# A change to a kernel

A Trainium2 kernel in Tile for eight cores. Each change is traced through the code before it is run; then its result is given, and at the end why.

## The inputs

From the reference program:

~~~python
kernel_name = 'mk_sandwich_d1_jaxref_r4_e4b3e1'
~~~

The reference program's inputs, by name, type and shape, before any split over the cores:

~~~text
L0_attn_x: bfloat16 [8, 512, 256]
L0_attn_W_qkv: bfloat16 [768, 256]
L0_attn_W_o: bfloat16 [256, 256]
L0_attn_W_LTM: bfloat16 [16, 16, 16]
L0_attn_V_gs: bfloat16 [16]
L0_attn_V_T0: bfloat16 [16]
L0_attn_beta_tau: bfloat16 [16]
L0_attn_beta_gm: bfloat16 [16]
L0_attn_C_ch: bfloat16 [16]
L0_attn_gamma: bfloat16 [16]
L0_attn_alpha_ppd: bfloat16 [1]
L0_attn_IC_threshold: bfloat16 [1]
L0_ffn_W_fc: bfloat16 [1024, 256]
L0_ffn_W_proj: bfloat16 [256, 1024]
~~~

## The kernel

This version passes the check below.

~~~python
import ml_dtypes
import numpy as np
from concourse import mybir
from concourse.replica_groups import CoreAddress, get_dma_mask_from_physical, logical_to_physical_core_id
F32, F16, BF16 = mybir.dt.float32, mybir.dt.float16, mybir.dt.bfloat16
ALU = mybir.AluOpType
ACT = mybir.ActivationFunctionType
EPS = 1e-5
SCALE = 256.0
def input_shard_spec():
    eight = ("core_a", "core_b", "hbm")
    return {"L0_attn_x": (eight, None, None), "L0_ffn_W_fc": (eight, None), "L0_ffn_W_proj": (None, eight)}
def _spike_thresholds(beta=0.9, threshold=1.0, steps=5):
    f = np.float32
    def count(y):
        mem, n = f(0), 0
        for _ in range(steps):
            reset = f(1.0) if mem - f(threshold) > 0 else f(0.0)
            mem = f(f(f(beta) * mem) + y) - f(reset * f(threshold))
            n += int(mem - f(threshold) > 0)
        return n
    res = []
    for k in range(1, steps + 1):
        lo, hi = f(0), f(4)
        while True:
            mid = f((np.float64(lo) + np.float64(hi)) / 2)
            if mid <= lo or mid >= hi:
                break
            if count(mid) >= k:
                hi = mid
            else:
                lo = mid
        res.append(float(lo))
    return res
def _constants():
    p = np.arange(128)
    eye = np.eye(128)
    blk = (p[:, None] // 16 == p[None, :] // 16).astype(np.float64)
    perm = np.zeros((128, 128))
    perm[p, (p % 16) * 8 + p // 16] = 1
    ind = (p[:, None] % 16 == np.arange(16)[None, :]).astype(np.float64)
    mh = (p[:, None] // 16 == np.arange(8)[None, :]).astype(np.float64)
    sel = np.zeros((128, 4, 128))
    for g in range(2):
        sel[g * 8 + p % 8, g, p] = 1
        sel[g * 8 + p // 16, 2 + g, p] = 1
    cb = np.concatenate([eye, eye - blk / 16, blk / 16, perm, ind, mh], 1)
    dl, h = np.meshgrid(np.arange(4), np.arange(8), indexing="ij")
    me = ((p[:, None, None] // 8 % 4 == dl) & (p[:, None, None] % 8 == h)).reshape(128, 32)
    ch = np.concatenate([eye, np.repeat(me, 16, axis=1), mh], 1)
    cen = (np.eye(256) - 1 / 256).reshape(2, 128, 256).transpose(1, 0, 2).reshape(128, 512)
    return (cb.astype(ml_dtypes.bfloat16), sel[:16].reshape(16, 512).astype(ml_dtypes.bfloat16),
            ch.astype(np.float16), cen.astype(np.float16))
def kernel(tc, ins, outs):
    nc = tc.nc
    x_in, out = ins["L0_attn_x"], outs[0]
    theta = _spike_thresholds()
    cb_np, sel_np, ch_np, cen_np = _constants()
    cb_d = nc.inline_tensor(cb_np, name="const_bf")
    sel_d = nc.inline_tensor(sel_np, name="const_sel")
    ch_d = nc.inline_tensor(ch_np, name="const_fp")
    cen_d = nc.inline_tensor(cen_np, name="const_cen")
    v, s, pe, gp = nc.vector, nc.scalar, nc.tensor, nc.gpsimd
    E = mybir.EngineType
    with (
        tc.sbuf_pool(name="res", bufs=1) as res,
        tc.sbuf_pool(name="wk", bufs=3) as wk,
        tc.sbuf_pool(name="w2", bufs=2) as w2,
        tc.sbuf_pool(name="w4", bufs=4) as w4,
    ):
      with (
        tc.psum_pool(name="pev", bufs=2) as pev,
        tc.psum_pool(name="pp", bufs=2) as pp,
        tc.psum_pool(name="ps", bufs=1) as ps,
        tc.psum_pool(name="py", bufs=1) as py,
      ):
        s.preload_act_table_set("natural_log_exp_and_others")
        def T(shape, dt, name):
            return res.tile(shape, dt, name=name)
        def bank(name="sm", dt=F32, shape=None):
            pool = {"sm": ps, "P": pp, "y": py, "ev": pev}[name]
            return pool.tile([128] + list(shape or [512]), dt, name=name)
        def ev():
            return pev.tile([128, 2, 512], F32, name="ev")
        zz = T([128, 512], BF16, "zz")
        v.memset(zz[:], 0.0)
        xb = T([128, 4, 256], BF16, "xb")
        xv = x_in[:, :, :].rearrange("o (c j) d -> c (o j) d", j=4)
        wqkv = T([128, 6, 256], BF16, "wqkv")
        wqv = ins["L0_attn_W_qkv"][:, :].rearrange("(b p) d -> p b d", p=128)
        cb = T([128, cb_np.shape[1]], BF16, "cb")
        selt = T([16, 512], BF16, "selt")
        ch = T([128, ch_np.shape[1]], F16, "ch")
        cen = T([128, 2, 256], F16, "cen")
        wn = T([128, 2, 16], BF16, "wn")
        pr = [T([16, 4], BF16, f"pr{i}") for i in range(2)]
        wo = T([128, 2, 256], BF16, "wo")
        wfl = T([128, 4, 128], BF16, "wfl")
        def param(eng, i):
            n = ["V_gs", "V_T0", "beta_tau", "C_ch", "beta_gm", "gamma", "alpha_ppd", "IC_threshold"][i]
            src = ins["L0_attn_" + n][:].rearrange("(h o) -> h o", o=1)
            eng.dma_start(out=pr[i // 4][:, i % 4 : i % 4 + 1], in_=src if i < 6 else src.broadcast_to([16, 1]))
        nc.sync.dma_start(out=xb[:, 0:2], in_=xv[:, 0:2])
        s.dma_start(out=xb[:, 2:4], in_=xv[:, 2:4])
        gp.dma_start(out=wn[:], in_=ins["L0_attn_W_LTM"][:, :, :].rearrange("(g h) d e -> (h d) g e", g=2))
        nc.sync.dma_start(out=wqkv[:, 2:6], in_=wqv[:, 2:6])
        param(gp, 2)
        param(s, 0)
        nc.sync.dma_start(out=cb[:], in_=cb_d[:, :])
        param(gp, 3)
        param(s, 1)
        nc.sync.dma_start(out=selt[:], in_=sel_d[:, :])
        nc.sync.dma_start(out=ch[:], in_=ch_d[:, :])
        param(gp, 4)
        param(gp, 5)
        nc.sync.dma_start(out=wqkv[:, 0:2], in_=wqv[:, 0:2])
        param(nc.sync, 6)
        param(nc.sync, 7)
        nc.sync.dma_start(out=wfl[:, 0:2], in_=ins["L0_ffn_W_fc"][:, :].rearrange("p (b d) -> p b d", b=2))
        nc.sync.dma_start(out=wfl[:, 2:4], in_=ins["L0_ffn_W_proj"][:, :].rearrange("(b p) d -> p b d", p=128))
        nc.sync.dma_start(out=wo[:], in_=ins["L0_attn_W_o"][:, :].rearrange("(b p) d -> p b d", p=128))
        nc.sync.dma_start(out=cen[:], in_=cen_d[:, :].rearrange("p (k d) -> p k d", k=2))
        identb, mcen, j16, permc, ind, mhb = (
            cb[:, 0:128], cb[:, 128:256], cb[:, 256:384], cb[:, 384:512], cb[:, 512:528], cb[:, 528:536])
        sel = selt[:].rearrange("p (q m) -> p q m", q=4)
        identh, mexp, mhh = ch[:, 0:128], ch[:, 128:640], ch[:, 640:648]
        XR = T([128, 4, 2, 4, 4, 4, 8], F16, "XR")
        S = T([128, 8, 514], F16, "S")
        rd = T([128, 4, 2, 16], F16, "rd")
        rp = T([128, 5, 2, 16], F32, "rp")
        rc4 = T([128, 2, 4, 4, 128], F32, "rc4")
        every = [T([128, 7, 256], BF16, f"every{j}") for j in range(4)]
        mine = [T([128, 256], BF16, f"mine{j}") for j in range(4)]
        wfp = T([128, 4, 128], F16, "wfp")
        wfT8 = T([128, 8, 512], F16, "wfT8")
        cc_ctx = tc.collective(replica_groups=[list(range(8))], shared_outs=[e[:] for e in every] + [wfT8[:]], sems=5)
        cc = cc_ctx.__enter__()
        order = tc.manual_schedule(engines={E.PE, E.DVE, E.Activation, E.Pool})
        order.__enter__()
        for e in every:
            gp.memset(e[:].rearrange("p r d -> p (r d)").bitcast(mybir.dt.uint32), 0)
        gp.memset(S[:, :, 0:1], 0.0)
        gp.memset(rd[:, 3], 1.0)
        gp.memset(rp[:, 0], 1.0)
        def rstd_of(var, name, n, eps=EPS, scale=1.0):
            t = w2.tile([128, n], F32, name="ln_" + name)
            s.activation(t[:], var, ACT.Ln, bias=eps, scale=scale)
            r = w2.tile([128, n], F32, name="rs_" + name)
            s.activation(r[:], t[:], ACT.Exp, scale=-0.5)
            return r
        def warm(n):
            w = ev()
            for _ in range(n):
                pe.matmul(w[:, 0], zz[:, 0:128], zz[:], start=True, stop=True)
        warm(9)
        st1 = T([128, 4, 6], F32, "st1")
        mv1 = T([128, 4, 2], F32, "mv1")
        rs1 = [None, None]
        for h in range(2):
            for j in (2 * h, 2 * h + 1):
                v.bn_stats(st1[:, j, :], xb[:, j, :])
            for j in (2 * h, 2 * h + 1):
                v.bn_aggr(mv1[:, j, :], st1[:, j, :])
            rs1[h] = rstd_of(mv1[:, 2 * h : 2 * h + 2, 1], "l1", 2)
        wqT = T([128, 2, 256], F16, "wqT")
        wkT = T([128, 2, 256], F16, "wkT")
        wvT = T([128, 2, 2, 16, 8], F16, "wvT")
        tk = bank(shape=[2, 256])
        for kt in range(2):
            for g in range(2):
                pe.matmul(tk[:, kt, g * 128 : (g + 1) * 128], wqkv[:, 2 + g, kt * 128 : (kt + 1) * 128], mcen, start=True, stop=True)
        s.copy(wkT[:], tk[:])
        bd = T([128, 2, 8, 16], BF16, "bd")
        for g in range(2):
            gp.tensor_tensor(
                bd[:, g], mhb.unsqueeze(2).broadcast_to([128, 8, 16]), wn[:, g].unsqueeze(1).broadcast_to([128, 8, 16]), op=ALU.mult)
        gp.memset(XR[:].rearrange("p j g q l m h -> p (j g q l m h)").bitcast(mybir.dt.uint32), 0)
        xn = T([128, 4, 256], F16, "xn")
        xnT = T([128, 2, 4, 128], F16, "xnT")
        tps = []
        for h in range(2):
            tps.append(bank("P", F16, [2, 2, 128]))
            for j in (2 * h, 2 * h + 1):
                v.tensor_scalar(xn[:, j, :], xb[:, j, :], mv1[:, j, 0:1], rs1[h][:, j % 2 : j % 2 + 1], op0=ALU.subtract, op1=ALU.mult)
                for kt in range(2):
                    pe.transpose(tps[h][:, kt, j % 2, :], xn[:, j, kt * 128 : (kt + 1) * 128], identh)
            s.copy(xnT[:, :, 2 * h : 2 * h + 2, :], tps[h][:])
            if h == 0:
                tv = bank("ev", BF16, [4, 128])
                for kt in range(2):
                    for g in range(2):
                        pe.transpose(tv[:, kt * 2 + g, :], wqkv[:, 4 + g, kt * 128 : (kt + 1) * 128], identb)
        s.copy(wvT[:].rearrange("p k g d h -> p (k g) d h"), tv[:].rearrange("p k (h d) -> p k d h", h=8))
        nm1 = T([128, 4], F32, "nm1")
        def per_head(dst, t):
            for i in range(4):
                pe.matmul(dst[:, i // 2, (i % 2) * 8 : (i % 2) * 8 + 4], sel[:, i, :], t[:], start=True, stop=True)
        pv_ps = bank(shape=[6, 16])
        pe.matmul(pv_ps[:, 0:2, :], permc, wn[:], start=True, stop=True)
        for g in range(2):
            pe.matmul(pv_ps[:, 2 + g, :], bd[:, g].rearrange("p h e -> p (h e)"), ind, start=True, stop=True)
        per_head(pv_ps[:, 4:6, :], pr[0])
        pvs = T([128, 6, 16], F32, "pvs")
        v.tensor_copy(pvs[:, 0:4], pv_ps[:, 0:4])
        v.tensor_copy(pvs[:, 4:6].rearrange("p a (b i) -> p a b i", i=8)[:, :, :, 0:4], pv_ps[:, 4:6].rearrange("p a (b i) -> p a b i", i=8)[:, :, :, 0:4])
        pv = pvs[:, 0:4, :]
        prm = pvs[:, 4:6, :].rearrange("p a (b i) -> p (a b) i", i=8)
        def project(lhs, t):
            for kt in range(2):
                pe.matmul(t, lhs(kt), xnT[:, kt].rearrange("p j c -> p (j c)"), start=kt == 0, stop=kt == 1)
        q16 = [T([128, 512], F16, f"q16_{g}") for g in range(2)]
        k16 = [T([128, 512], F16, f"k16_{g}") for g in range(2)]
        v16 = [T([128, 512], F16, f"v16_{g}") for g in range(2)]
        qz = [T([128, 4, 128], F16, f"qz_{g}") for g in range(2)]
        ksq = [T([128, 512], BF16, f"ksq_{g}") for g in range(2)]
        kps = [None, None]
        def k_proj(g):
            kps[g] = bank("y")
            project(lambda kt: wkT[:, kt, g * 128 : (g + 1) * 128], kps[g][:])
            s.activation(ksq[g][:], kps[g][:], ACT.Square)
        def v_proj(g, name):
            vp = bank(name)
            project(lambda kt: wvT[:, kt, g].rearrange("p d h -> p (d h)"), vp[:])
            return vp
        def q_proj(g, name):
            qp = bank(name)
            project(lambda kt: wqT[:, kt, g * 128 : (g + 1) * 128], qp[:])
            s.copy(q16[g][:], qp[:])
        def q_zero(g):
            gp.tensor_copy(qz[g][:].rearrange("p j c -> p (j c)"), q16[g][:])
            gp.memset(qz[g][:, :, 0:1], 0.0)
        def k_var(g, name):
            kv = bank(name)
            pe.matmul(kv[:], j16, ksq[g][:], start=True, stop=True)
            kl = w2.tile([128, 512], F32, name="kl")
            s.activation(kl[:], kv[:], ACT.Ln, bias=EPS)
            return kl
        def k_exp(kl):
            s.activation(kl[:], kl[:], ACT.Exp, scale=-0.5)
        def k_norm(g, kl):
            v.tensor_tensor(k16[g][:], kps[g][:], kl[:], op=ALU.mult)
        def b16(ap):
            return ap.broadcast_to([128, 4, 16])
        def b2(i):
            return prm[:, 2:4, i : i + 1].broadcast_to([128, 2, 16])
        def bb(i):
            return prb[:, :, i : i + 1].broadcast_to([128, 2, 16])
        k_proj(0)
        dv = T([128, 4, 1], F32, "dv")
        v.tensor_tensor(dv[:], prm[:, :, 0:1], prm[:, :, 1:2], op=ALU.subtract)
        V4 = T([128, 4, 16], F32, "V4")
        v.tensor_tensor(V4[:], pv, b16(dv[:]), op=ALU.add)
        ab = T([128, 4, 16], F32, "ab")
        v.scalar_tensor_tensor(ab[:], V4[:], -1.0, V4[:], op0=ALU.mult, op1=ALU.max)
        s.activation(ab[:], ab[:], ACT.Exp, scale=-1.0)
        s.activation(ab[:], ab[:], ACT.Ln, bias=1.0)
        nbt = T([128, 4, 1], F32, "nbt")
        v.reciprocal(nbt[:], prm[:, :, 3:4])
        v.scalar_tensor_tensor(nbt[:], prm[:, :, 2:3], -1.0, nbt[:], op0=ALU.mult, op1=ALU.mult)
        wB = T([128, 2, 16], F16, "wB")
        XW = T([128, 2, 16, 8], F16, "XW")
        gp.tensor_scalar(wB[:], pv[:, 2:4, :], SCALE, None, op0=ALU.mult)
        gp.tensor_tensor(
            XW[:].rearrange("p g d h -> p (g d) h"), wB[:].rearrange("p g d -> p (g d)").unsqueeze(2).broadcast_to([128, 32, 8]),
            mhh.unsqueeze(1).broadcast_to([128, 32, 8]), op=ALU.mult)
        gp.tensor_scalar(nm1[:], mv1[:, :, 0], -1.0, None, op0=ALU.mult)
        vp0 = v_proj(0, "P")
        tq = bank(dt=BF16, shape=[2, 256])
        for kt in range(2):
            for g in range(2):
                pe.transpose(tq[:, kt, g * 128 : (g + 1) * 128], wqkv[:, g, kt * 128 : (kt + 1) * 128], identb)
        v.tensor_copy(v16[0][:], vp0[:])
        v.tensor_copy(wqT[:], tq[:])
        kl0 = k_var(0, "P")
        sp = T([128, 4, 16], F32, "sp")
        v.scalar_tensor_tensor(sp[:], V4[:], 0.0, ab[:], op0=ALU.max, op1=ALU.add)
        lnr = T([128, 4, 16], F32, "lnr")
        v.tensor_tensor(lnr[:], sp[:], b16(nbt[:]), op=ALU.mult)
        for j in range(3):
            s.activation(rd[:, j], lnr[:, 0:2], ACT.Exp, scale=float(3 - j))
        k_exp(kl0)
        XE = T([128, 2, 4, 32, 16], F16, "XE")
        def build_xe(g, a, b):
            m = slice(a * 8, b * 8)
            n = (b - a) * 8
            v.tensor_tensor(
                XE[:, g, :, m],
                mexp.rearrange("p (m e) -> p m e", e=16)[:, m].unsqueeze(1).broadcast_to([128, 4, n, 16]),
                rd[:, :, g].unsqueeze(2).broadcast_to([128, 4, n, 16]),
                op=ALU.mult,
            )
        pb_ps = bank(shape=[2, 16])
        per_head(pb_ps, pr[1])
        prb = T([128, 2, 4], F32, "prb")
        v.tensor_copy(prb[:], pb_ps[:, 1].rearrange("p (b i) -> p b i", i=8)[:, :, 0:4])
        warm(3)
        sg = T([128, 2, 16], F32, "sg")
        v.tensor_tensor(sg[:], V4[:, 2:4], sp[:, 2:4], op=ALU.subtract)
        th = T([128, 2, 16], F32, "th")
        v.tensor_tensor(th[:], sp[:, 2:4], b2(2), op=ALU.mult)
        v.tensor_tensor(th[:], th[:], bb(3), op=ALU.subtract)
        build_xe(0, 0, 1)
        v.tensor_tensor(th[:], th[:], bb(2), op=ALU.mult)
        v.tensor_single_scalar(th[:], th[:], 30.0, op=ALU.min)
        s.activation(rp[:, 4], lnr[:, 2:4], ACT.Exp, scale=4.0)
        s.activation(sg[:], sg[:], ACT.Exp)
        s.activation(th[:], th[:], ACT.Exp, scale=2.0)
        for w in (1, 2, 3):
            s.activation(rp[:, w], lnr[:, 2:4], ACT.Exp, scale=float(w))
        def build_rc4(g, dl):
            src = rp[:, 4, g].rearrange("p (q l) -> p q l", l=4)[:, :, dl : dl + 1].broadcast_to([128, 4, 128])
            if g == 0:
                gp.tensor_copy(rc4[:, g, dl], src)
            else:
                s.copy(rc4[:, g, dl], src)
            gp.memset(rc4[:, g, dl, :, 0:1], 0.0)
        for dl in range(4):
            build_rc4(0, dl)
        k_norm(0, kl0)
        build_xe(0, 1, 4)
        y16 = [T([128, 512], F16, f"y16_{g}") for g in range(2)]
        ys, ves, Us, Gs, rs_, qks = [None] * 2, {}, {}, {}, {}, {}
        def expand(u):
            g, dl = divmod(u, 4)
            ves[u] = wk.tile([128, 4, 512], F16, name="ve")
            Us[u] = wk.tile([128, 4, 512], F16, name="U")
            for i in range(2):
                e = ev()
                for j in range(4):
                    for q in (2 * i, 2 * i + 1):
                        pe.matmul(
                            e[:, q % 2, j * 128 : (j + 1) * 128],
                            XE[q * 32 : (q + 1) * 32, g, j, dl * 8 : (dl + 1) * 8].rearrange("p h e -> p (h e)"),
                            v16[g][q * 32 : (q + 1) * 32, j * 128 : (j + 1) * 128],
                            start=True, stop=True)
                s.copy(ves[u][:, 2 * i : 2 * i + 2, :], e[:])
        def outer(u, i, eng):
            pair = slice(2 * i, 2 * i + 2)
            eng.tensor_tensor(
                Us[u][:, pair, :], ves[u][:, pair, :], k16[u // 4][:].unsqueeze(1).broadcast_to([128, 2, 512]), op=ALU.mult)
        def state_mm(u):
            P = bank("P")
            for j in range(4):
                pe.matmul(P[:].rearrange("p (q c) -> p q c", q=4), identh, Us[u][:, :, j * 128 : (j + 1) * 128], start=j == 0, stop=j == 3)
            return P
        def scan(u, P):
            g, dl = divmod(u, 4)
            v.tensor_tensor_scan(S[:, u, 1:513], rc4[:, g, dl].rearrange("p q c -> p (q c)"), P[:], 0.0, op0=ALU.mult, op1=ALU.add)
        def query(u):
            g = u // 4
            G = Gs[u] = wk.tile([128, 4, 4, 128], F16, name="G")
            v.tensor_tensor(
                G[:], S[:, u, 0:512].rearrange("p (q c) -> p q c", q=4).unsqueeze(2).broadcast_to([128, 4, 4, 128]),
                qz[g][:].unsqueeze(1).broadcast_to([128, 4, 4, 128]), op=ALU.mult)
        def lag_qk(g, l, eng):
            n = (4 - l) * 128
            qk = qks[g, l] = wk.tile([128, 512], F16, name="qk")
            eng.tensor_tensor(qk[:, 0:n], q16[g][:, l * 128 : 512], k16[g][:, 0:n], op=ALU.mult)
        def lag_z(g, l):
            n = (4 - l) * 128
            z = bank()
            pe.matmul(z[:, 0:n], XB[:, l, g].rearrange("p d h -> p (d h)"), qks[g, l][:, 0:n], start=True, stop=True)
            z16 = wk.tile([128, 512], F16, name="z16")
            s.copy(z16[:, 0:n], z[:, 0:n])
            rs_[g, l] = z16
        def lag_r(g, l):
            n = (4 - l) * 128
            r16 = wk.tile([128, 512], F16, name="r16")
            v.tensor_tensor(r16[:, 0:n], rs_[g, l][:, 0:n], v16[g][:, 0:n], op=ALU.mult)
            rs_[g, l] = r16
        def lag_acc(g, l):
            pe.matmul(ys[g][:, l * 128 : 512], identh, rs_[g, l][:, 0 : 512 - l * 128], start=False, stop=False, skip_group_check=True)
        def open_y(g):
            ys[g] = bank("y")
            pe.matmul(ys[g][:], XW[:, g].rearrange("p d h -> p (d h)"), q16[g][:], start=True, stop=False, skip_group_check=True)
        def readout(u):
            g, dl = divmod(u, 4)
            for j in range(4):
                for q in range(4):
                    pe.matmul(
                        ys[g][q * 32 : (q + 1) * 32, j * 128 : (j + 1) * 128],
                        XR[:, j, g, q, dl].rearrange("p m h -> p (m h)"),
                        Gs[u][:, q, j, :], start=False, stop=dl == 3, skip_group_check=True)
        expand(0)
        warm(3)
        q_proj(0, "P")
        q_zero(0)
        k_proj(1)
        expand(1)
        vp1 = v_proj(1, "sm")
        outer(0, 0, v)
        gb = T([128, 2, 1], F32, "gb")
        v.scalar_tensor_tensor(gb[:], prb[:, :, 0:1], SCALE, prb[:, :, 1:2], op0=ALU.mult, op1=ALU.mult)
        cf = T([128, 2, 16], F32, "cf")
        v.tensor_tensor(cf[:], sp[:, 2:4], sg[:], op=ALU.mult)
        v.tensor_scalar_add(th[:], th[:], 1.0)
        v.reciprocal(th[:], th[:])
        outer(0, 1, v)
        v.tensor_scalar(th[:], th[:], -2.0, 1.0, op0=ALU.mult, op1=ALU.add)
        v.tensor_tensor(cf[:], cf[:], gb[:].broadcast_to([128, 2, 16]), op=ALU.mult)
        v.tensor_tensor(cf[:], cf[:], th[:], op=ALU.mult)
        CR = T([128, 5, 2, 16], F32, "CR")
        v.tensor_tensor(CR[:], rp[:], cf[:].unsqueeze(1).broadcast_to([128, 5, 2, 16]), op=ALU.mult)
        XB = T([128, 4, 2, 16, 8], F16, "XB")
        gp.tensor_tensor(
            XB[:].rearrange("p l g d h -> p (l g d) h"),
            CR[:, 0:4].rearrange("p l g d -> p (l g d)").unsqueeze(2).broadcast_to([128, 128, 8]),
            mhh.unsqueeze(1).broadcast_to([128, 128, 8]), op=ALU.mult)
        def build_xr():
            v.tensor_tensor(
                XR[:].rearrange("p j g q l m h -> p (j g q) (l m) h")[:, :, 0:16:5, :],
                CR[:, 1:5].rearrange("p w g (q l) -> p (w g q) l", l=4).unsqueeze(3).broadcast_to([128, 32, 4, 8]),
                mhh.unsqueeze(1).unsqueeze(1).broadcast_to([128, 32, 4, 8]), op=ALU.mult)
        woT = T([128, 2, 256], F16, "woT")
        wop = T([128, 4, 16, 8], F16, "wop")
        def wo_t():
            to = bank(shape=[2, 256])
            for g in range(2):
                for b in range(2):
                    pe.matmul(to[:, g, :], wop[:, b * 2 + g].rearrange("p d h -> p (d h)"), cen[:, b, :], start=b == 0, stop=b == 1)
            s.copy(woT[:], to[:])
        def ffn_weights():
            tf = bank(dt=BF16, shape=[4, 128])
            for b in range(4):
                pe.transpose(tf[:, b, :], wfl[:, b, :], identb)
            s.copy(wfp[:], tf[:])
            inc = cc.remote_dma_broadcast_einops(
                wfT8[:], wfp[:].rearrange("p b f -> p (b f)"), remote_sem=cc.sems[4], repeat="R p f -> S p R f")
            cc.wait_inc(cc.sems[4], inc, acquire=[wfT8[:]])
        z_at = {1: [(0, 0)], 2: [(0, 1)], 3: [(0, 2), (0, 3)], 4: [(1, 0), (1, 3)], 5: [(1, 1), (1, 2)]}
        Ps = {0: state_mm(0)}
        s.copy(v16[1][:], vp1[:])
        expand(2)
        kl1 = k_var(1, "sm")
        outer(1, 0, v)
        for u in range(8):
            if u < 7:
                if u == 0:
                    outer(1, 1, v)
                Ps[u + 1] = state_mm(u + 1)
            if u > 0:
                for gl in z_at.get(u - 2, ()):
                    lag_acc(*gl)
            if u == 1:
                k_exp(kl1)
                k_norm(1, kl1)
            scan(u, Ps[u])
            if u == 0:
                build_xe(1, 0, 1)
            if u < 6:
                outer(u + 2, 0, gp)
                outer(u + 2, 1, v)
            for gl in z_at.get(u - 1, ()):
                lag_r(*gl)
            query(u)
            if u == 0:
                build_xr()
                build_xe(1, 1, 4)
            if u == 1:
                open_y(0)
            if 1 <= u <= 4:
                readout(u - 1)
            if u < 5:
                expand(u + 3)
            for gl in z_at.get(u, ()):
                lag_z(*gl)
            for gl in z_at.get(u + 1, ()):
                lag_qk(*gl, gp)
            if u == 0:
                q_proj(1, "sm")
            if u == 1:
                q_zero(1)
                ffn_weights()
            if 2 <= u < 6:
                build_rc4(1, u - 2)
            if u == 4:
                gp.tensor_copy(wop[:], wo[:].rearrange("p b (g h d) -> p (b g) d h", g=2, h=8))
            if u == 5:
                s.activation(y16[0][:], ys[0][:], ACT.Copy, scale=1.0 / SCALE)
                wo_t()
                open_y(1)
                readout(4)
            if u == 6:
                readout(5)
            if u == 7:
                readout(6)
        readout(7)
        for h in range(2):
            s.activation(y16[1][:, h * 256 : (h + 1) * 256], ys[1][:, h * 256 : (h + 1) * 256], ACT.Copy, scale=1.0 / SCALE)
        order.__exit__(None, None, None)
      with (
        tc.psum_pool(name="pa", bufs=4) as pa,
        tc.psum_pool(name="ph", bufs=2) as ph,
        tc.psum_pool(name="pb", bufs=2) as pb,
      ):
        order = tc.manual_schedule(engines={E.PE})
        order.__enter__()
        w8 = wfT8[:].rearrange("p r (b f) -> p r b f", b=4)
        st = [{} for _ in range(4)]
        def sumsq(src, name, bias=None):
            a = w4.tile([128, 1], F32, name="ss" + name)
            junk = w4.tile([128, 256], F16, name="junk")
            s.activation(junk[:], src, ACT.Square, bias=0.0 if bias is None else bias, accum_out=a[:])
            return a
        def t0(j):
            op = st[j]["op"] = pa.tile([128, 256], F32, name="pa")[:]
            for g in range(2):
                pe.matmul(op, y16[g][:, j * 128 : (j + 1) * 128], woT[:, g, :], start=g == 0, stop=g == 1)
            st[j]["rs"] = rstd_of(sumsq(op, "a")[:], f"a{j}", 1, scale=1 / 256)
        def t1(j):
            x2 = st[j]["x2"] = w4.tile([128, 256], F32, name="x2")
            v.scalar_tensor_tensor(x2[:], st[j]["op"], st[j]["rs"][:], xb[:, j, :], op0=ALU.mult, op1=ALU.add)
            st[j]["rsb"] = rstd_of(sumsq(x2[:], "b", nm1[:, j : j + 1])[:], f"b{j}", 1, scale=1 / 256)
        def t2(j):
            xf = w4.tile([128, 256], F16, name="xf")
            tp = pb.tile([128, 2, 128], F16, name="pb")
            v.tensor_scalar(xf[:], st[j]["x2"][:], mv1[:, j, 0:1], st[j]["rsb"][:], op0=ALU.subtract, op1=ALU.mult)
            for kt in range(2):
                pe.transpose(tp[:, kt, :], xf[:, kt * 128 : (kt + 1) * 128], identh)
            xfT = st[j]["xfT"] = w4.tile([128, 2, 128], F16, name="xfT")
            v.tensor_copy(xfT[:], tp[:])
        def t3(j):
            h16 = st[j]["h16"] = w4.tile([128, 8, 128], F16, name="h16")
            hr = w4.tile([128, 8, 128], F16, name="hr")
            for half in range(2):
                hp = ph.tile([128, 4, 128], F32, name="ph")
                sl = slice(4 * half, 4 * half + 4)
                for f in range(4):
                    for kt in range(2):
                        pe.matmul(hp[:, f, :], w8[:, 4 * half + f, kt, :], st[j]["xfT"][:, kt, :], start=kt == 0, stop=kt == 1)
                s.activation(hr[:, sl], hp[:], ACT.Relu)
                (v if half else gp).tensor_tensor(h16[:, sl], hr[:, sl], hr[:, sl], op=ALU.mult)
        def t4(j):
            yp = pb.tile([128, 2, 128], F32, name="pb")
            for dk in range(2):
                for n, f in enumerate((4, 5, 6, 7, 0, 1, 2, 3)):
                    pe.matmul(yp[:, dk, :], w8[:, f, 2 + dk, :], st[j]["h16"][:, f, :], start=n == 0, stop=n == 7)
            yf = st[j]["yf"] = w4.tile([128, 256], F16, name="yf")
            s.copy(yf[:], yp[:].rearrange("p k c -> p (k c)"))
        def t5(j):
            cnt = st[j]["cnt"] = pa.tile([128, 256], F32, name="pa")[:]
            cmp = w4.tile([128, 5, 256], F16, name="cmp")
            acc = w4.tile([128, 2, 256], F16, name="acc")
            def spike(k):
                v.tensor_single_scalar(cmp[:, k], st[j]["yf"][:], theta[k], op=ALU.is_gt)
            spike(0)
            spike(1)
            gp.tensor_tensor(acc[:, 0], cmp[:, 0], cmp[:, 1], op=ALU.add)
            spike(2)
            spike(3)
            spike(4)
            v.tensor_tensor(acc[:, 1], cmp[:, 2], cmp[:, 3], op=ALU.add)
            v.tensor_tensor(acc[:, 1], acc[:, 1], cmp[:, 4], op=ALU.add)
            for n in (1, 0):
                for dk in range(2):
                    pe.matmul(cnt, acc[:, n, dk * 128 : (dk + 1) * 128], cen[:, dk, :], start=n == 1 and dk == 0, stop=n == 0 and dk == 1)
        def t6(j):
            rsc = rstd_of(sumsq(st[j]["cnt"], "c")[:], f"c{j}", 1, eps=25.0 * EPS, scale=1 / 256)
            v.scalar_tensor_tensor(mine[j][:], st[j]["cnt"], rsc[:], st[j]["x2"][:], op0=ALU.mult, op1=ALU.add)
        for j in range(4):
            t0(j)
        w = ph.tile([128, 512], F32, name="ph")
        for _ in range(10):
            pe.matmul(w[:], zz[:, 0:128], zz[:], start=True, stop=True)
        for f, j in (
            (t1, 0), (t1, 1), (t2, 0), (t1, 2), (t2, 1), (t1, 3), (t3, 0), (t2, 2), (t3, 1), (t2, 3), (t4, 0), (t3, 2), (t4, 1),
            (t5, 0), (t3, 3), (t6, 0), (t4, 2), (t5, 1), (t6, 1), (t4, 3), (t5, 2), (t6, 2), (t5, 3), (t6, 3)):
            f(j)
        order.__exit__(None, None, None)
        for arm in tc.SwitchCoreId([E.Pool], n=128):
            rank = arm.logical % 8
            chip = [logical_to_physical_core_id(arm.logical - rank + r, arm // 128) for r in range(8)]
            masks = [get_dma_mask_from_physical(p, chip[0]) for p in chip]
            root = CoreAddress.from_physical(chip[0])
            for j in range(4):
                if rank:
                    cc.remote_dma(
                        every[j][:, rank - 1, :], mine[j][:], remote_sem=cc.sems[j],
                        pid=root.pnc, routing_id=root.rid, dma_engine_mask=masks[rank])
                else:
                    cc.wait_inc(cc.sems[j], sum(m.bit_count() for m in masks[1:]), acquire=[every[j][:]])
        cc_ctx.__exit__(None, None, None)
        ov = out[:, :, :].rearrange("r (c j) d -> c j r d", j=4)
        for j in range(4):
            s.dma_start(out=ov[:, j, 0], in_=mine[j][:])
            nc.sync.dma_start(out=ov[:, j, 1:8], in_=every[j][:])
~~~

## The check

Each version is built for the chip and then run in the instruction-level simulator with its race detector on. The run must end, and the outputs must be finite and agree with the reference within bounds. A version can fail by a data race, a semaphore race, a deadlock, NaN or inf, wrong values, a read of memory that it has not written, or a refusal by the build. The simulator fills memory that was never written with NaN and refuses most reads of bytes that still belong to an earlier tile. Tile gives a tile its slot at its first write; tiles of one tag take their slots in the order in which the code first writes them, while other ready work may be reordered; a deadlock over slots is found when the kernel is built.

## Change 1, to the kernel above

~~~diff
--- before.py
+++ after.py
@@ -84,6 +84,9 @@
             return pev.tile([128, 2, 512], F32, name="ev")
         zz = T([128, 512], BF16, "zz")
         v.memset(zz[:], 0.0)
+        every = [T([128, 7, 256], BF16, f"every{j}") for j in range(4)]
+        for e in every:
+            v.memset(e[:], 0.0)
         xb = T([128, 4, 256], BF16, "xb")
         xv = x_in[:, :, :].rearrange("o (c j) d -> c (o j) d", j=4)
         wqkv = T([128, 6, 256], BF16, "wqkv")
@@ -129,7 +132,6 @@
         rd = T([128, 4, 2, 16], F16, "rd")
         rp = T([128, 5, 2, 16], F32, "rp")
         rc4 = T([128, 2, 4, 4, 128], F32, "rc4")
-        every = [T([128, 7, 256], BF16, f"every{j}") for j in range(4)]
         mine = [T([128, 256], BF16, f"mine{j}") for j in range(4)]
         wfp = T([128, 4, 128], F16, "wfp")
         wfT8 = T([128, 8, 512], F16, "wfT8")
@@ -137,8 +139,6 @@
         cc = cc_ctx.__enter__()
         order = tc.manual_schedule(engines={E.PE, E.DVE, E.Activation, E.Pool})
         order.__enter__()
-        for e in every:
-            gp.memset(e[:].rearrange("p r d -> p (r d)").bitcast(mybir.dt.uint32), 0)
         gp.memset(S[:, :, 0:1], 0.0)
         gp.memset(rd[:, 3], 1.0)
         gp.memset(rp[:, 0], 1.0)
@@ -557,6 +557,18 @@
         def t6(j):
             rsc = rstd_of(sumsq(st[j]["cnt"], "c")[:], f"c{j}", 1, eps=25.0 * EPS, scale=1 / 256)
             v.scalar_tensor_tensor(mine[j][:], st[j]["cnt"], rsc[:], st[j]["x2"][:], op0=ALU.mult, op1=ALU.add)
+        def send(j):
+            for arm in tc.SwitchCoreId([E.Pool], n=128):
+                rank = arm.logical % 8
+                chip = [logical_to_physical_core_id(arm.logical - rank + r, arm // 128) for r in range(8)]
+                masks = [get_dma_mask_from_physical(p, chip[0]) for p in chip]
+                root = CoreAddress.from_physical(chip[0])
+                if rank:
+                    cc.remote_dma(
+                        every[j][:, rank - 1, :], mine[j][:], remote_sem=cc.sems[j],
+                        pid=root.pnc, routing_id=root.rid, dma_engine_mask=masks[rank])
+                else:
+                    cc.wait_inc(cc.sems[j], sum(m.bit_count() for m in masks[1:]), acquire=[every[j][:]])
         for j in range(4):
             t0(j)
         w = ph.tile([128, 512], F32, name="ph")
@@ -566,19 +578,9 @@
             (t1, 0), (t1, 1), (t2, 0), (t1, 2), (t2, 1), (t1, 3), (t3, 0), (t2, 2), (t3, 1), (t2, 3), (t4, 0), (t3, 2), (t4, 1),
             (t5, 0), (t3, 3), (t6, 0), (t4, 2), (t5, 1), (t6, 1), (t4, 3), (t5, 2), (t6, 2), (t5, 3), (t6, 3)):
             f(j)
+            if f is t6:
+                send(j)
         order.__exit__(None, None, None)
-        for arm in tc.SwitchCoreId([E.Pool], n=128):
-            rank = arm.logical % 8
-            chip = [logical_to_physical_core_id(arm.logical - rank + r, arm // 128) for r in range(8)]
-            masks = [get_dma_mask_from_physical(p, chip[0]) for p in chip]
-            root = CoreAddress.from_physical(chip[0])
-            for j in range(4):
-                if rank:
-                    cc.remote_dma(
-                        every[j][:, rank - 1, :], mine[j][:], remote_sem=cc.sems[j],
-                        pid=root.pnc, routing_id=root.rid, dma_engine_mask=masks[rank])
-                else:
-                    cc.wait_inc(cc.sems[j], sum(m.bit_count() for m in masks[1:]), acquire=[every[j][:]])
         cc_ctx.__exit__(None, None, None)
         ov = out[:, :, :].rearrange("r (c j) d -> c j r d", j=4)
         for j in range(4):
~~~

### Trace

1. Hunks, in order.
 - Hunk 1: the four `every{j}` tiles ([128, 7, 256] BF16, pool `res`, bufs=1) are now made right after `zz`. Each is zeroed by `v.memset(e[:], 0.0)`, ahead of `tc.collective` and of the first `manual_schedule`.
 - Hunk 2: the old creation line goes.
 - Hunk 3: the four Pool memsets through a uint32 view go.
 - Hunk 4: adds `send(j)`, one `SwitchCoreId([E.Pool], n=128)` per j, touching `every[j]`, `mine[j]`, `cc.sems[j]`.
 - Hunk 5: calls `send(j)` after each `t6`, inside the PE manual order.
 - Hunk 5 as well: the single switch after `order.__exit__` goes.

2. Names and space. `every` is defined before its new loop and before `shared_outs=[e[:] for e in every] + [wfT8[:]]`. Tile names, shapes and dtype stay the same, so `res` holds the same tiles. One tile is 7·256·2 = 3584 bytes per partition, four are 14336 bytes, both before and after. Only the order of creation changes, and it is the same code on every core, so the remote address still agrees across cores. Nothing grows here.

3. Is the new memset legal and complete? VectorE writes SBUF, and BF16 zero needs no bitcast. `e[:]` covers 7·256 = 1792 elements on 128 partitions. The old view covered 896 uint32 words, the same 3584 bytes. All seven rank slots are written, so on ranks 1 to 7, where no data arrives, the final `every[j][:]` store reads zeros rather than NaN. Initialisation is intact.

4. Neighbours on DVE. Before the memsets stands `v.memset(zz[:], 0.0)`; after them, the first DVE work is `v.bn_stats(st1[:, j, :], xb[:, j, :])`. None touches `every`. The four memsets delay `bn_stats`, which is a matter of time only. They are traced before `order.__enter__()`, outside the manual order of DVE, and being ready at once they likely run ahead of it. No instruction ahead waits on something behind: `warm(9)` needs `zz`, which is written first. No cycle forms.

5. Can a peer's write to root's `every[j]` overtake root's memset? Root's memset used to be traced after `cc_ctx.__enter__()` and is now before it. The local half of the ordering is Tile's: `every` is handed over as a shared output after its write is recorded. The remote half is the collective's ready signalling, whose lines are not printed.
 What can be shown: a sender's `remote_dma` source is `mine[j]`, written by `t6`, which needs `h16` from `t3`, which reads `w8`, a view of `wfT8`. That is acquired by `cc.wait_inc(cc.sems[4], inc, acquire=[wfT8[:]])` after root's own broadcast has arrived.
 Root's broadcast is sent from `wfp`, copied by ScalarE in `ffn_weights` at u == 1. The transposes before it share PE program order with matmuls that depend on DVE work far behind the memsets: `scan(0)` and `outer` feed `state_mm(1)` and `state_mm(2)`. By step 4 the memsets likely run before the `manual_schedule` sequence of DVE. The moved write is therefore likely old by the time any peer can send. Semaphore 4 counts contributions from all eight cores, root's included, so a sender reaches `t3` only with root's part in.

6. Rank and mask arithmetic in `send`. For arm.logical = 0: rank 0, `chip` = cores 0..7, the arm waits for `sum(m.bit_count() for m in masks[1:])` on `cc.sems[0]`. For arm.logical = 3: rank 3, writes `every[0][:, 2, :]` with `masks[3]`. For arm.logical = 7: writes `[:, 6, :]`, the last slot of seven. For 127: rank 7, `chip` starts at 120. The destination is [128, 256] BF16 and so is `mine[j]`. The lines are those of the removed block, with j now an argument. No index shifts.

7. Semaphore values. Each j has its own `cc.sems[j]`, j = 0..3, and the wfT8 broadcast uses `sems[4]`; five were asked for. On `sems[0]` the only increments are the seven senders' in `send(0)`, and root waits for their full sum. On `sems[3]` likewise from `send(3)`. A chunk-1 completion cannot fill the count for chunk 0. The Trainium skill's DMA page warns that two DMAs in flight on one semaphore can satisfy a wait early; here seven senders share one, but only the total of all of them is waited for, so no partial count is accepted.

8. Does `if f is t6: send(j)` fire properly? The tuple contains (t6,0), (t6,1), (t6,2), (t6,3), in that order, one each. `for f in range(4)` inside `t3` is local to `t3`, as is the `f` of `t4`, so the outer `f` keeps the stage function. Four sends, j = 0, 1, 2, 3.

9. Is `mine[j]` ready at `send(j)`? `v.scalar_tensor_tensor(mine[j][:], ...)` is traced immediately before. `remote_dma` takes `mine[j][:]` as its source, so Tile records the read after write and makes Pool wait on DVE. Nobody writes `mine[j]` later; the final `s.dma_start` only reads it. That ordering is closed by the dependence on the tile.

10. Can root's Pool wait block the chain? After (t6,0) the Pool work that remains in the trace is the `gp.tensor_tensor(acc[:, 0], ...)` of t5(1), t5(2) and t5(3); t3(3) is already traced, so all four first-half squarings on Pool are traced ahead of `send(0)` and likely run ahead of it.
 On root, Pool stops in `wait_inc(sems[0])`. Then `acc[:, 0]` of t5(1) waits, so the second pair of count matmuls (n = 0), which reads `acc[:, 0]`, waits on PE.
 What must peers do to release it? Each peer finishes t6(0) and sends. Nothing a peer does up to that point needs root after the wfT8 broadcast, which precedes. Peers have no `wait_inc` in their arms. So `sems[0]` fills, root moves to t5(1), t6(1), `send(1)`, and so on to j = 3. In the other direction a peer needs nothing from root's chunk waits. The graph is acyclic.

11. Does PE order on root add a cycle? Behind t5(1) stand t6(1) (no PE), t4(3), t5(2), t5(3). All follow t5(1) in the PE order, and none feeds `mine[0]` or any peer's t6(0). If Tile moves t5(1)'s Pool add before the switch, it is only earlier. Closed by the order tuple.

12. Slots across the switch. `pa` has bufs=4: four `op` tiles, then four `cnt`. `cnt` j = 0 reuses `op` 0's slot after t1(0) reads it. `pb` has two slots under one tag: tp0, tp1, tp2, tp3, yp0, yp1, yp2, yp3; yp2 needs yp0 released by `s.copy(yf)`, which does not involve Pool. `w4` tags have four slots for `cmp`, `acc` and `xf`, one per j. Tags such as `junk` and `ssa` have one tile per j as well. The switch holds no pool tile except `every[j]` and `mine[j]`, both in `res`. No slot waits for a later send.

13. Is control flow inside `manual_schedule(engines={E.PE})` accepted? The switch names Pool only, and the manual order covers PE only, so no switched instruction falls under the manual engine set. The switch as a whole is a scheduling unit, and the PE work before and after is not in it. Whether the builder has some other check on a switch inside a manual order is not printed; this is the residual risk. The PSUM pools were already open around the old switch.

14. Exit and stores. `cc_ctx.__exit__` follows all four sends, after `order.__exit__`. The output DMA reads `every[j][:, 0:7]`, acquired on root by `acquire=[every[j][:]]` and zeroed elsewhere. Values stay as they were: only the moment of sending moves.

15. Weighing. The riskiest new access is root's wait on Pool in the middle of the tail, closed by the fact that peers' arms contain only `cc.remote_dma` and their t6(0) depends on nothing after the wfT8 broadcast. The moved memset is earlier than before and complete. What remains is an unseen builder check on the switch within the manual order. The forecast is a pass.

Verdict before the run: it passes the check (chance of passing: 73 in 100).

### Result

The version passed the check.

## Why change 1 passed

A near version read memory that it had not written, or went out of bounds:

~~~text
concourse.bass_interp.WorkerFailure: Worker process crashed during simulation: 2 (exit code 1), 3 (exit code 1), 4 (exit code 1), 7 (exit code 1), 8 (exit code 1)
Worker 2 raised RuntimeError: Attempt to read data for sbuf tensor every0_157 (id: 23) accessed memory that's uninitialized
(The other workers' errors are in this exception's `raised`, and on stderr.)
~~~

From that version to this one:

~~~diff
--- before.py
+++ after.py
@@ -85,4 +85,7 @@
         zz = T([128, 512], BF16, "zz")
         v.memset(zz[:], 0.0)
+        every = [T([128, 7, 256], BF16, f"every{j}") for j in range(4)]
+        for e in every:
+            v.memset(e[:], 0.0)
         xb = T([128, 4, 256], BF16, "xb")
         xv = x_in[:, :, :].rearrange("o (c j) d -> c (o j) d", j=4)
@@ -130,5 +133,4 @@
         rp = T([128, 5, 2, 16], F32, "rp")
         rc4 = T([128, 2, 4, 4, 128], F32, "rc4")
-        every = [T([128, 7, 256], BF16, f"every{j}") for j in range(4)]
         mine = [T([128, 256], BF16, f"mine{j}") for j in range(4)]
         wfp = T([128, 4, 128], F16, "wfp")
~~~

Moving `every` ahead of the collective could most easily have lost the zeroing. The rule comes from the check and the near version's message: a store that reads SBUF bytes that nothing wrote is refused. Only the core whose `rank` is 0 receives into `every[j]`. On ranks 1 to 7 the sends go to the root's copy, yet every core runs `nc.sync.dma_start(out=ov[:, j, 1:8], in_=every[j][:])`. There, `v.memset(e[:], 0.0)` is the only local writer, and it covers all 7·256 = 1792 elements in each partition of each tile.

The near version creates the tiles with no such memset. Its message, "sbuf tensor every0_157 ... accessed memory that's uninitialized", names the tile but not the instruction. In the printed code only that final store reads `every[j]`.

The earlier kernel was protected by its Pool memset, traced after `cc_ctx.__enter__()`. The new one is recorded before the tile goes into `shared_outs`. Peer data cannot be zeroed over: a sender's `mine[j]` depends on `wfT8`, including the root's share, and the root sends that after vector work queued behind the memsets.

The waits declared in the four split sends hold no engine. Here `cc.wait_inc` without `block_collective=True` executes nothing, and this core's later reads and writes of `every[j]` wait.

The trace in hindsight. Step 3 decided it: all seven slots are zeroed on ranks that receive nothing.

Step 10 is false: "Pool stops in `wait_inc(sems[0])`". The call only declares the count and holds no engine; later accesses of `every[j]` wait. Step 6 makes the same mistake in "the arm waits for", and step 15 repeats it as "root's wait on Pool in the middle of the tail". The cycle sought there could not arise from that call.

Step 12 is false: "`junk` and `ssa` have one tile per j as well". `ssa` has, but `sumsq` makes `junk` for "a", "b" and "c", so 3·4 = 12 tiles share 4 slots.

Step 5 is wrong in one detail: `scan(0)` does not feed `state_mm`. The state matmuls read `Us`, which `outer` writes; `scan(0)` only frees the `P` slot that `state_mm(2)` needs. The order on vector work that the step wanted still holds.

Steps 5 and 13 left unprinted ready signalling and builder checks open. The pass settles both for the build and simulator; a chip was not run.

To carry over. When a buffer filled only by remote sends moves, check that a local write still covers it on every core that later reads it but receives nothing, and that this write comes before any peer can send.
